# A change to a kernel

A Trainium2 kernel in Tile. Each change is traced through the code before it is run; then its result is given, and at the end why.

## The inputs

From the reference program:

~~~python
kernel_name = 'mk_prb_d1_jaxref_r4_515a58'
~~~

The reference program's inputs, by name, type and shape:

~~~text
L0_attn_hidden_states: float32 [1, 2048, 512]
L0_attn_w_qkv: float32 [1536, 512]
L0_attn_w_o: float32 [512, 512]
L0_ffn_gate_W_packed: int32 [4096, 256]
L0_ffn_gate_scales: float32 [4096, 16]
L0_ffn_up_W_packed: int32 [4096, 256]
L0_ffn_up_scales: float32 [4096, 16]
L0_ffn_down_W_packed: int32 [512, 2048]
L0_ffn_down_scales: float32 [512, 128]
~~~

## The kernel

This version passes the check below.

~~~python
import math
from contextlib import ExitStack
import concourse.bass as bass
import concourse.tile as tile
from concourse import mybir
from concourse._compat import with_exitstack
from concourse.masks import make_causal_mask, make_identity
F16 = mybir.dt.float16
BF16 = mybir.dt.bfloat16
F32 = mybir.dt.float32
F32R = mybir.dt.float32r
I32 = mybir.dt.int32
AF = mybir.ActivationFunctionType
ALU = mybir.AluOpType
AX = mybir.AxisListType
PSUM = bass.MemoryType.PSUM
P = 128
S = 2048
H = 512
HEADS = 16
D = H // HEADS
NT = S // P
TB = 512
NTB = S // TB
NK = H // P
NOG = H // P
NP = HEADS // 2
FF = 4096
GN = 512
NG = FF // GN
NC = GN // P
EPS = 1e-5
MASKED = -3.0e38
GELU_A = math.sqrt(0.044715)
GELU_B = 0.7978845608028654
LEAD = 20
@with_exitstack
def block_kernel(
    ctx: ExitStack,
    tc: tile.TileContext,
    x: bass.AP,
    w_qk: bass.AP,
    w_v: bass.AP,
    w_o: bass.AP,
    packed: bass.AP,
    scales: bass.AP,
    out: bass.AP,
):
    nc = tc.nc
    const = ctx.enter_context(tc.tile_pool(name="const", bufs=1))
    res = ctx.enter_context(tc.tile_pool(name="res", bufs=1))
    ident = const.tile([P, P], F32, tag="ident", name="ident")
    make_identity(nc, ident)
    causal = const.tile([P, P], F32, tag="causal", name="causal")
    make_causal_mask(nc, causal, mask_val=MASKED)
    ident_h = const.tile([P, P], BF16, tag="ident_h", name="ident_h")
    nc.vector.tensor_copy(ident_h, ident)
    mask_qk = const.tile([P, P], BF16, tag="mask_qk", name="mask_qk")
    nc.vector.tensor_copy(mask_qk, causal)
    mask_kq = const.tile([P, P], BF16, tag="mask_kq", name="mask_kq")
    nc.gpsimd.memset(causal, 0.0)
    nc.gpsimd.affine_select(
        out=causal,
        in_=causal,
        compare_op=ALU.is_ge,
        fill=MASKED,
        base=0,
        pattern=[[1, P]],
        channel_multiplier=-1,
    )
    nc.vector.tensor_copy(mask_kq, causal)
    ones_h = const.tile([64, P], BF16, tag="ones_h", name="ones_h")
    nc.vector.memset(ones_h, 1.0)
    qscale = const.tile([P, 1], F32, tag="qscale", name="qscale")
    nc.vector.memset(qscale[:64], 1.0 / math.sqrt(D))
    nc.vector.memset(qscale[64:], 1.0)
    xnT = [res.tile([P, NK, TB], F32, tag=f"xnT{b}", name=f"xnT{b}") for b in range(NTB)]
    turn = [0]
    def evacuate(dst, src):
        turn[0] += 1
        if turn[0] % 2:
            nc.vector.tensor_copy(dst, src)
        else:
            nc.scalar.copy(dst, src)
    late_stack = ExitStack()
    late = late_stack.enter_context(tc.tile_pool(name="late", bufs=1, side="right"))
    aT = [late.tile([P, S], F32, tag=f"aT{og}", name=f"aT{og}") for og in range(NOG)]
    with (
        tc.manual_schedule(),
        tc.tile_pool(name="small", bufs=4) as small,
        tc.tile_pool(name="wa", bufs=2) as wa,
        tc.tile_pool(name="vals", bufs=1) as vals,
        tc.tile_pool(name="nat", bufs=2) as natp,
        tc.tile_pool(name="tops", bufs=4) as topsp,
        tc.tile_pool(name="neg", bufs=4) as negp,
        tc.tile_pool(name="ps_s", bufs=2, space=PSUM) as ps_s,
        tc.tile_pool(name="ps_t", bufs=2, space=PSUM) as ps_t,
        tc.tile_pool(name="ps_1", bufs=1, space=PSUM) as ps_1,
        tc.tile_pool(name="ps_av", bufs=1, space=PSUM) as ps_av,
        ExitStack() as attn,
    ):
        v = [vals.tile([P, 4, NP, 3, D], F32, tag=f"v{b}", name=f"v{b}") for b in range(NTB)]
        for b in range(NTB):
            nc.gpsimd.memset(v[b][:, :, :, 1, :], 1.0)
        parts = [vals.tile([P, 4, 64], BF16, tag=f"parts{i}", name=f"parts{i}") for i in range(2)]
        for i in range(2):
            nc.gpsimd.memset(parts[i], 0.0)
        def load_pair(p):
            w = wa.tile([P, NK, P], F32, tag="wqk", name=f"wqk{p}")
            nc.sync.dma_start(out=w, in_=w_qk[p].rearrange("p (k o) -> p k o", k=NK))
            return w
        begin = ExitStack()
        xp = begin.enter_context(tc.tile_pool(name="x", bufs=1))
        xnp = begin.enter_context(tc.tile_pool(name="xn", bufs=2))
        xs = []
        for t in range(NT):
            xt = xp.tile([P, H], F32, tag=f"x{t % 8}", name=f"x{t}")
            nc.sync.dma_start(out=xt, in_=x[t * P : (t + 1) * P, :])
            xs.append(xt)
            if t == 3:
                wqk_next = load_pair(0)
                wv = xp.tile([P, NK, H], F32, tag="wv", name="wv")
                nc.sync.dma_start(out=wv, in_=w_v.rearrange("p (k o) -> p k o", k=NK))
        def normalize(b):
            mv = small.tile([P, 4, 2], F32, tag="mv", name=f"mv{b}")
            for i in range(4):
                st = small.tile([P, 6], F32, tag="st", name=f"st{b}_{i}")
                nc.vector.bn_stats(st, xs[4 * b + i])
                nc.vector.bn_aggr(mv[:, i, :], st)
            ve = small.tile([P, 4], F32, tag="ve", name=f"ve{b}")
            nc.vector.tensor_scalar(ve, mv[:, :, 1], EPS, None, ALU.add)
            sd = small.tile([P, 4], F32, tag="sd", name=f"sd{b}")
            nc.scalar.activation(sd, ve, AF.Sqrt)
            q = small.tile([P, 4], F32, tag="q", name=f"q{b}")
            nc.vector.reciprocal(q, sd)
            nc.vector.tensor_tensor(q, q, ve, ALU.mult)
            nc.vector.tensor_tensor(q, q, sd, ALU.add)
            nc.vector.tensor_scalar(q, q, 0.5, None, ALU.mult)
            rstd = small.tile([P, 4], F32, tag="rstd", name=f"rstd{b}")
            nc.vector.reciprocal(rstd, q)
            for i in range(4):
                xn = xnp.tile([P, NK, 8, 16], F32, tag="xn", name=f"xn{b}_{i}")
                nc.vector.tensor_scalar(
                    xn,
                    xs[4 * b + i].rearrange("p (b r k) -> p k r b", b=16, r=8),
                    mv[:, i, 0:1],
                    rstd[:, i : i + 1],
                    ALU.subtract,
                    ALU.mult,
                )
                pt = ps_s.tile([P, NK, P], F32, tag="s", name=f"ptx{b}_{i}")
                for k in range(NK):
                    nc.tensor.transpose(
                        pt[:, k, :], xn[:, k].rearrange("p r b -> p (r b)"), ident
                    )
                evacuate(xnT[b][:, :, i * P : (i + 1) * P], pt)
        def project_values(t):
            ps = ps_s.tile([P, H], F32, tag="s", name=f"ps_v{t}")
            for k in range(NK):
                nc.tensor.matmul(
                    ps,
                    lhsT=xnT[t // 4][:, k, (t % 4) * P : (t % 4 + 1) * P],
                    rhs=wv[:, k, :],
                    start=(k == 0),
                    stop=(k == NK - 1),
                )
            evacuate(
                v[t // 4][:, t % 4, :, ::2, :],
                ps.rearrange("p (a h d) -> p a h d", a=NP, h=2),
            )
        for b in range(NTB):
            normalize(b)
            for i in range(4):
                project_values(4 * b + i)
        begin.close()
        q4p = attn.enter_context(tc.tile_pool(name="q4", bufs=14, reuse_waits="tile"))
        k4p = attn.enter_context(tc.tile_pool(name="k4", bufs=16, reuse_waits="tile"))
        probs = attn.enter_context(tc.tile_pool(name="probs", bufs=2, reuse_waits="tile"))
        sump = attn.enter_context(tc.tile_pool(name="sump", bufs=2, reuse_waits="tile"))
        q4, k4 = {}, {}
        def project_block(p, b):
            for h in range(2):
                q4[p, h, b] = q4p.tile([P, TB], F32R, tag="q4", name=f"q4_{p}_{h}_{b}")
                k4[p, h, b] = k4p.tile([P, TB], F32R, tag="k4", name=f"k4_{p}_{h}_{b}")
            w = wqk[p]
            ps = ps_1.tile([P, TB], F32, tag="ps1", name=f"ps_qk{p}_{b}")
            for k in range(NK):
                nc.tensor.matmul(
                    ps,
                    lhsT=w[:, k, :],
                    rhs=xnT[b][:, k, :],
                    start=(k == 0),
                    stop=(k == NK - 1),
                )
            hi = natp.tile([P, TB], F32R, tag="hi", name=f"hi{p}_{b}")
            nc.scalar.activation(hi, ps, AF.Copy, scale=qscale)
            lo = natp.tile([P, TB], F32R, tag="lo", name=f"lo{p}_{b}")
            nc.vector.scalar_tensor_tensor(
                lo, ps, qscale, hi.bitcast(F32), ALU.mult, ALU.subtract
            )
            for h in range(2):
                qr, kr = slice(D * h, D * (h + 1)), slice(64 + D * h, 64 + D * (h + 1))
                for i, (qpart, kpart) in enumerate(((hi, hi), (hi, lo), (lo, hi), (lo, lo))):
                    rows = slice(D * i, D * (i + 1))
                    nc.sync.dma_start(out=q4[p, h, b][rows].bitcast(F32), in_=qpart[qr].bitcast(F32))
                    nc.sync.dma_start(out=k4[p, h, b][rows].bitcast(F32), in_=kpart[kr].bitcast(F32))
        items = []
        for p in range(NP):
            items += [(p, qb) for qb in (range(NTB) if p % 2 == 0 else reversed(range(NTB)))]
        tops, negs = {}, {}
        def maxima(p, qb, i, c):
            if (p, qb) not in tops:
                tops[p, qb] = topsp.tile([P, 4, 2, NTB], F32, tag="tops", name=f"tops{p}_{qb}")
            top = tops[p, qb]
            w = TB if c < qb else (i + 1) * P
            for h in range(2):
                ps = ps_s.tile([P, TB], F32, tag="s", name=f"ps_s{p}_{qb}_{i}_{c}_{h}")
                nc.tensor.matmul(
                    ps[:, :w],
                    lhsT=q4[p, h, qb][:, i * P : (i + 1) * P],
                    rhs=k4[p, h, c][:, :w],
                    start=True,
                    stop=(c < qb),
                )
                if c == qb:
                    nc.tensor.matmul(
                        ps[:, w - P : w], lhsT=ident_h, rhs=mask_qk, start=False, stop=True
                    )
                nc.vector.tensor_reduce(top[:, i, h, c : c + 1], ps[:, :w], AX.X, ALU.max)
        def negate(p, qb):
            n = len(negs)
            negm = negp.tile([P, 4, 2], F32, tag="negm", name=f"negm{p}_{qb}")
            nc.vector.tensor_reduce(
                negm, tops[p, qb][:, :, :, : qb + 1], AX.X, ALU.max, negate=True
            )
            part = parts[n % 2].rearrange("p i (h w) -> p i h w", h=2)
            for j in range(3):
                nc.vector.tensor_copy(part[:, :, :, j], negm)
                if j < 2:
                    nc.vector.tensor_tensor(negm, negm, part[:, :, :, j], ALU.subtract)
            pt = ps_1.tile([64, TB], BF16, tag="ps1", name=f"pm{p}_{qb}")
            for i in range(4):
                nc.tensor.transpose(pt[:, i * P : (i + 1) * P], parts[n % 2][:, i, :], ident_h)
            negs[p, qb] = negp.tile([64, TB], BF16, tag="neg", name=f"neg{p}_{qb}")
            nc.vector.tensor_copy(negs[p, qb], pt)
        def exponentials(p, qb, kt):
            c0 = max(0, kt - 4 * qb) * P
            ps = ps_t.tile([P, 2, TB], F32, tag="t", name=f"ps_t{p}_{qb}_{kt}")
            for h in range(2):
                nc.tensor.matmul(
                    ps[:, h, c0:],
                    lhsT=k4[p, h, kt // 4][:, (kt % 4) * P : (kt % 4 + 1) * P],
                    rhs=q4[p, h, qb][:, c0:],
                    start=True,
                    stop=False,
                )
                if kt >= 4 * qb:
                    nc.tensor.matmul(
                        ps[:, h, c0 : c0 + P], lhsT=ident_h, rhs=mask_kq, start=False, stop=False
                    )
            for h in range(2):
                rows = slice(32 * h, 32 * h + 3)
                nc.tensor.matmul(
                    ps[:, h, c0:],
                    lhsT=ones_h[rows, :],
                    rhs=negs[p, qb][rows, c0:],
                    start=False,
                    stop=True,
                )
            prob = probs.tile([P, 2, TB], F32, tag="prob", name=f"prob{p}_{qb}_{kt}")
            nc.scalar.activation(prob[:, :, c0:], ps[:, :, c0:], AF.Exp)
            return prob
        avs = {}
        def attend(p, qb, kt, prob):
            if kt == 0:
                avs[p, qb] = ps_av.tile([P, TB], F32, tag="av", name=f"av{p}_{qb}")
            av = avs[p, qb]
            c0 = max(0, kt - 4 * qb) * P
            for h in range(2):
                vo = v[kt // 4][:, kt % 4, p].rearrange("p a d -> p (a d)")
                nc.tensor.matmul(
                    av[64 * h : 64 * (h + 1), c0:],
                    lhsT=vo[:, D * h : D * (h + 2)],
                    rhs=prob[:, h, c0:],
                    start=(kt == 0),
                    stop=(kt == 4 * qb + 3),
                )
            if kt == 4 * qb + 3:
                sums = sump.tile([P, TB], F32, tag="sums", name=f"sums{p}_{qb}")
                for h in range(2):
                    j = 2 * (p % 2) + h
                    rows = slice(D * j, D * (j + 1))
                    nc.scalar.copy(sums[rows], av[D * (1 + h) : D * (2 + h)])
                for h in range(2):
                    j = 2 * (p % 2) + h
                    rows = slice(D * j, D * (j + 1))
                    nc.vector.reciprocal(sums[rows], sums[rows])
                    nc.vector.tensor_tensor(
                        aT[p // 2][rows, qb * TB : (qb + 1) * TB],
                        av[96 * h : 96 * h + D],
                        sums[rows],
                        ALU.mult,
                    )
        ones = [(p, qb, i, c) for p, qb in items for i in range(4) for c in range(qb + 1)]
        twos = [(p, qb, kt) for p, qb in items for kt in range(4 * qb + 4)]
        left = {(p, qb): 4 * (qb + 1) for p, qb in items}
        wqk = {0: wqk_next}
        def first(n):
            p, qb, i, c = ones[n]
            maxima(p, qb, i, c)
            left[p, qb] -= 1
            if left[p, qb] == 0:
                negate(p, qb)
        for b in range(NTB):
            project_block(0, b)
        wqk[1] = load_pair(1)
        for n in range(LEAD):
            first(n)
        held = None
        for n, (p, qb, kt) in enumerate(twos):
            prob = exponentials(p, qb, kt)
            if n + LEAD < len(ones):
                first(n + LEAD)
            if held is not None:
                attend(*held)
            held = (p, qb, kt, prob)
            own = n % 40
            if p + 1 < NP and own in (2, 4, 6, 8):
                project_block(p + 1, own // 2 - 1)
                if own == 8 and p + 2 < NP:
                    wqk[p + 2] = load_pair(p + 2)
        attend(*held)
    accp = ctx.enter_context(tc.tile_pool(name="acc", bufs=1, reuse_waits="tile"))
    stage = ctx.enter_context(tc.tile_pool(name="stage", bufs=1, reuse_waits="tile"))
    wp = ctx.enter_context(tc.tile_pool(name="w", bufs=2, reuse_waits="tile"))
    tp = ctx.enter_context(tc.tile_pool(name="deq", bufs=1, reuse_waits="tile"))
    wop = late_stack.enter_context(
        tc.tile_pool(name="wo", bufs=1, side="right", reuse_waits="tile")
    )
    ps_g = ctx.enter_context(tc.tile_pool(name="ps_g", bufs=2, space=PSUM))
    ps_u = ctx.enter_context(tc.tile_pool(name="ps_u", bufs=2, space=PSUM))
    ps_o = ctx.enter_context(tc.tile_pool(name="ps_o", bufs=4, space=PSUM))
    def load_group(g):
        pk = stage.tile([P, 3, 2 * GN], I32, tag="pk", name=f"pk{g}")
        nc.sync.dma_start(out=pk, in_=packed[g].rearrange("p (m w) -> p m w", m=3))
        sc = stage.tile([P, 3, GN], F32, tag="sc", name=f"sc{g}")
        for r in range(8):
            nc.sync.dma_start(
                out=sc[16 * r : 16 * (r + 1)], in_=scales[g].rearrange("b (m w) -> b m w", m=3)
            )
        return pk, sc
    staged = load_group(0)
    wo = [wop.tile([P, H], F32, tag=f"wo{og}", name=f"wo{og}") for og in range(NOG)]
    for og in range(NOG):
        nc.sync.dma_start(out=wo[og], in_=w_o[og])
    acc = [accp.tile([P, H], F32, tag=f"acc{t}", name=f"acc{t}") for t in range(NT)]
    for t in range(NT):
        nc.sync.dma_start(out=acc[t], in_=x[t * P : (t + 1) * P, :])
    for t in range(NT):
        po = ps_o.tile([P, H], F32, tag="o", name=f"po{t}")
        for og in range(NOG):
            nc.tensor.matmul(
                po,
                lhsT=aT[og][:, t * P : (t + 1) * P],
                rhs=wo[og],
                start=(og == 0),
                stop=(og == NOG - 1),
            )
        nc.vector.tensor_tensor(acc[t], acc[t], po, ALU.add)
    late_stack.close()
    ip = ctx.enter_context(tc.tile_pool(name="inter", bufs=2, side="right", reuse_waits="tile"))
    ep = ctx.enter_context(tc.tile_pool(name="elem", bufs=3, side="right", reuse_waits="tile"))
    def dequantize(g, m, staged):
        pk, sc = staged
        words = pk[:, m, :]
        n = 2 * GN
        code = tp.tile([P, n], I32, tag="sign", name=f"code{g}_{m}")
        nc.vector.tensor_scalar(code, words, 0xFF, None, ALU.bitwise_and)
        spread = tp.tile([P, n], I32, tag="spread", name=f"spread{g}_{m}")
        nc.vector.scalar_tensor_tensor(
            spread, code, 12, code, ALU.logical_shift_left, ALU.bitwise_or
        )
        y = tp.tile([P, n], I32, tag="y", name=f"y{g}_{m}")
        nc.vector.tensor_scalar(
            y, spread, 9, 0x0E000E00, ALU.logical_shift_left, ALU.bitwise_and
        )
        nc.vector.tensor_scalar(y, y, 0x40004000, None, ALU.bitwise_or)
        sign = tp.tile([P, n], I32, tag="sign", name=f"sign{g}_{m}")
        nc.vector.tensor_scalar(
            sign, spread, 12, 0x80008000 - (1 << 32), ALU.logical_shift_left, ALU.bitwise_and
        )
        y16 = y.bitcast(F16)
        mag = tp.tile([P, n], I32, tag="mag", name=f"mag{g}_{m}")
        mag16 = mag.bitcast(F16)
        nc.vector.tensor_scalar(mag16, y16, 4.0, -4.0, ALU.min, ALU.add)
        nc.vector.tensor_tensor(mag16, mag16, y16, ALU.add)
        nc.vector.tensor_tensor(mag, mag, sign, ALU.bitwise_or)
        w = wp.tile([P, NK, GN], F32, tag=f"w{m}", name=f"w{g}_{m}")
        codes = mag16.rearrange("p (c n nib) -> p c n nib", c=2, nib=2)
        for c in range(2):
            for nib in range(2):
                nc.vector.scalar_tensor_tensor(
                    w[:, 2 * c + nib, :], codes[:, c, :, nib], 0.25, sc[:, m, :], ALU.mult, ALU.mult
                )
        return w
    def gate_and_up(g, b, ws):
        inter = ip.tile([P, NC, TB], F32, tag="inter", name=f"inter{g}_{b}")
        for c in range(NC):
            cols = slice(c * P, (c + 1) * P)
            pg = ps_g.tile([P, TB], F32, tag="g", name=f"pg{g}_{b}_{c}")
            pu = ps_u.tile([P, TB], F32, tag="u", name=f"pu{g}_{b}_{c}")
            for ps, w in ((pg, ws[0]), (pu, ws[1])):
                for k in range(NK):
                    nc.tensor.matmul(
                        ps,
                        lhsT=w[:, k, cols],
                        rhs=xnT[b][:, k, :],
                        start=(k == 0),
                        stop=(k == NK - 1),
                    )
            e = ep.tile([P, TB], F32, tag="e", name=f"e{g}_{b}_{c}")
            nc.scalar.activation(e, pg, AF.Square, scale=GELU_A)
            nc.vector.scalar_tensor_tensor(e, e, 1.0, pg, ALU.add, ALU.mult)
            th = ep.tile([P, TB], F32, tag="th", name=f"th{g}_{b}_{c}")
            nc.scalar.activation(th, e, AF.Tanh, scale=GELU_B)
            nc.vector.scalar_tensor_tensor(th, th, 1.0, pg, ALU.add, ALU.mult)
            nc.vector.scalar_tensor_tensor(inter[:, c, :], th, 0.5, pu, ALU.mult, ALU.mult)
        return inter
    def down(g, b, inter, w):
        for i in range(4):
            t = 4 * b + i
            po = ps_o.tile([P, H], F32, tag="o", name=f"pd{g}_{t}")
            for c in range(NC):
                nc.tensor.matmul(
                    po,
                    lhsT=inter[:, c, i * P : (i + 1) * P],
                    rhs=w[:, c, :],
                    start=(c == 0),
                    stop=(c == NC - 1),
                )
            nc.vector.tensor_tensor(acc[t], acc[t], po, ALU.add)
            if g == NG - 1:
                nc.sync.dma_start(out=out[t * P : (t + 1) * P, :], in_=acc[t])
    ws = [dequantize(0, m, staged) for m in range(3)]
    held = None
    for g in range(NG):
        coming = []
        if g + 1 < NG:
            staged = load_group(g + 1)
        for b in range(NTB):
            inter = gate_and_up(g, b, ws)
            if held is not None:
                down(*held)
            held = (g, b, inter, ws[2])
            if g + 1 < NG and b < 3:
                coming.append(dequantize(g + 1, b, staged))
        if g + 1 < NG:
            ws = coming
    down(*held)
def _arranged(a):
    import numpy as np
    x = np.asarray(a["L0_attn_hidden_states"]).reshape(S, H)
    w = np.asarray(a["L0_attn_w_qkv"])
    w_qk = w[: 2 * H].reshape(2, NP, 2 * D, 16, 8, 4)
    w_qk = w_qk.transpose(1, 4, 3, 5, 0, 2).reshape(NP, P, NK * P)
    w_v = w[2 * H :].reshape(H, 16, 8, 4).transpose(2, 1, 3, 0).reshape(P, NK * H)
    w_o = np.asarray(a["L0_attn_w_o"]).T.reshape(NOG, P, H)
    def wide(w):
        w = np.asarray(w).reshape(NG, 16, 8, 4, 16, 8, 2)
        return w.transpose(0, 5, 4, 6, 3, 2, 1).reshape(NG, P, 2 * GN)
    def wide_scales(s):
        return np.asarray(s).reshape(NG, 16, 8, 4, 16).transpose(0, 4, 3, 2, 1).reshape(NG, 16, GN)
    wd = np.asarray(a["L0_ffn_down_W_packed"]).reshape(H, NG, 16, 8, 2)
    wd = wd.transpose(1, 3, 2, 4, 0).reshape(NG, P, 2 * H)
    sd = np.asarray(a["L0_ffn_down_scales"]).reshape(H, NG, 16).transpose(1, 2, 0)
    packed = np.concatenate(
        [wide(a["L0_ffn_gate_W_packed"]), wide(a["L0_ffn_up_W_packed"]), wd], axis=2
    )
    scales = np.concatenate(
        [wide_scales(a["L0_ffn_gate_scales"]), wide_scales(a["L0_ffn_up_scales"]), sd], axis=2
    )
    named = {
        "x": x, "w_qk": w_qk, "w_v": w_v, "w_o": w_o, "packed": packed, "scales": scales
    }
    return {n: np.ascontiguousarray(v) for n, v in named.items()}
def kernel(**inputs):
    import concourse.bacc as bacc
    from concourse.bass_utils import run_bass_kernel_spmd
    arrays = _arranged(inputs)
    nc = bacc.Bacc("TRN2", target_bir_lowering=False, num_devices=1)
    args = [
        nc.dram_tensor(n, v.shape, mybir.dt.from_np(v.dtype), kind="ExternalInput").ap()
        for n, v in arrays.items()
    ]
    out = nc.dram_tensor("out", (S, H), F32, kind="ExternalOutput").ap()
    with tile.TileContext(nc) as tc:
        block_kernel(tc, *args, out)
    r = run_bass_kernel_spmd(nc, [arrays], core_ids=[0])
    return r.results[0]["out"].reshape(1, S, H)
~~~

## The check

Each version is built for the chip and then run in the instruction-level simulator with its race detector on. The run must end, and the outputs must be finite and agree with the reference within bounds. A version can fail by a data race, a semaphore race, a deadlock, NaN or inf, wrong values, a read of memory that it has not written, or a refusal by the build. The simulator fills memory that was never written with NaN and refuses most reads of bytes that still belong to an earlier tile. Tile gives a tile its slot at its first write; tiles of one tag take their slots in the order in which the code first writes them, while other ready work may be reordered; a deadlock over slots is found when the kernel is built. The race detector takes semaphore waits and drains, with what follows from them, as order. Queue order serves between TensorE's matmuls and transposes, except in the row-tile case below; on another engine it does not order a compute instruction's write after an earlier compute instruction's read, whatever the distance. It also counts as data races, when nothing orders them, two engines on one PSUM bank and 32-partition quadrant, reads included; two matmuls from different row tiles of one tiling mode into one bank and quadrant; and two Pool instructions in which different Q7 cores both read or both write the same 16 partitions, the cores being counted from each operand's start partition. A wait on an engine's compute instruction covers its earlier compute instructions. Most reads of SBUF or PSUM bytes last written under another tensor's name are refused, padding included.

## Change 1, to the kernel above

~~~diff
--- before.py
+++ after.py
@@ -33,7 +33,7 @@
 MASKED = -3.0e38
 GELU_A = math.sqrt(0.044715)
 GELU_B = 0.7978845608028654
-LEAD = 20
+STEPS = NTB * (NTB + 1) * 2
 @with_exitstack
 def block_kernel(
     ctx: ExitStack,
@@ -51,37 +51,26 @@
     res = ctx.enter_context(tc.tile_pool(name="res", bufs=1))
     ident = const.tile([P, P], F32, tag="ident", name="ident")
     make_identity(nc, ident)
-    causal = const.tile([P, P], F32, tag="causal", name="causal")
-    make_causal_mask(nc, causal, mask_val=MASKED)
-    ident_h = const.tile([P, P], BF16, tag="ident_h", name="ident_h")
-    nc.vector.tensor_copy(ident_h, ident)
-    mask_qk = const.tile([P, P], BF16, tag="mask_qk", name="mask_qk")
-    nc.vector.tensor_copy(mask_qk, causal)
-    mask_kq = const.tile([P, P], BF16, tag="mask_kq", name="mask_kq")
-    nc.gpsimd.memset(causal, 0.0)
+    mask_qk = const.tile([P, P], F32, tag="mask_qk", name="mask_qk")
+    make_causal_mask(nc, mask_qk, mask_val=MASKED)
+    mask_kq = const.tile([P, P], F32, tag="mask_kq", name="mask_kq")
+    nc.gpsimd.memset(mask_kq, 0.0)
     nc.gpsimd.affine_select(
-        out=causal,
-        in_=causal,
+        out=mask_kq,
+        in_=mask_kq,
         compare_op=ALU.is_ge,
         fill=MASKED,
         base=0,
         pattern=[[1, P]],
         channel_multiplier=-1,
     )
-    nc.vector.tensor_copy(mask_kq, causal)
-    ones_h = const.tile([64, P], BF16, tag="ones_h", name="ones_h")
+    ident_h = const.tile([P, P], BF16, tag="ident_h", name="ident_h")
+    nc.vector.tensor_copy(ident_h, ident)
+    ones_h = const.tile([P, P], BF16, tag="ones_h", name="ones_h")
     nc.vector.memset(ones_h, 1.0)
-    qscale = const.tile([P, 1], F32, tag="qscale", name="qscale")
-    nc.vector.memset(qscale[:64], 1.0 / math.sqrt(D))
-    nc.vector.memset(qscale[64:], 1.0)
+    ones = const.tile([P, D], F32, tag="ones", name="ones")
+    nc.vector.memset(ones, 1.0)
     xnT = [res.tile([P, NK, TB], F32, tag=f"xnT{b}", name=f"xnT{b}") for b in range(NTB)]
-    turn = [0]
-    def evacuate(dst, src):
-        turn[0] += 1
-        if turn[0] % 2:
-            nc.vector.tensor_copy(dst, src)
-        else:
-            nc.scalar.copy(dst, src)
     late_stack = ExitStack()
     late = late_stack.enter_context(tc.tile_pool(name="late", bufs=1, side="right"))
     aT = [late.tile([P, S], F32, tag=f"aT{og}", name=f"aT{og}") for og in range(NOG)]
@@ -90,176 +79,120 @@
         tc.tile_pool(name="small", bufs=4) as small,
         tc.tile_pool(name="wa", bufs=2) as wa,
         tc.tile_pool(name="vals", bufs=1) as vals,
-        tc.tile_pool(name="nat", bufs=2) as natp,
+        tc.tile_pool(name="qk", bufs=8) as qkp,
         tc.tile_pool(name="tops", bufs=4) as topsp,
-        tc.tile_pool(name="neg", bufs=4) as negp,
-        tc.tile_pool(name="ps_s", bufs=2, space=PSUM) as ps_s,
+        tc.tile_pool(name="neg", bufs=8) as negp,
+        tc.tile_pool(name="probs", bufs=3) as probs,
+        tc.tile_pool(name="sums", bufs=5) as sump,
+        tc.tile_pool(name="ps_s", bufs=1, space=PSUM) as ps_s,
         tc.tile_pool(name="ps_t", bufs=2, space=PSUM) as ps_t,
         tc.tile_pool(name="ps_1", bufs=1, space=PSUM) as ps_1,
         tc.tile_pool(name="ps_av", bufs=1, space=PSUM) as ps_av,
-        ExitStack() as attn,
     ):
-        v = [vals.tile([P, 4, NP, 3, D], F32, tag=f"v{b}", name=f"v{b}") for b in range(NTB)]
-        for b in range(NTB):
-            nc.gpsimd.memset(v[b][:, :, :, 1, :], 1.0)
-        parts = [vals.tile([P, 4, 64], BF16, tag=f"parts{i}", name=f"parts{i}") for i in range(2)]
-        for i in range(2):
+        v = [vals.tile([P, 4, H], F32, tag=f"v{b}", name=f"v{b}") for b in range(NTB)]
+        parts = [vals.tile([P, 4, P], BF16, tag=f"parts{i}", name=f"parts{i}") for i in range(4)]
+        for i in range(4):
             nc.gpsimd.memset(parts[i], 0.0)
-        def load_pair(p):
-            w = wa.tile([P, NK, P], F32, tag="wqk", name=f"wqk{p}")
-            nc.sync.dma_start(out=w, in_=w_qk[p].rearrange("p (k o) -> p k o", k=NK))
+        def load_qk(og):
+            w = wa.tile([P, NK, 2, P], F32, tag="wqk", name=f"wqk{og}")
+            nc.sync.dma_start(out=w, in_=w_qk[og].rearrange("p (k a o) -> p k a o", k=NK, a=2))
             return w
-        begin = ExitStack()
-        xp = begin.enter_context(tc.tile_pool(name="x", bufs=1))
-        xnp = begin.enter_context(tc.tile_pool(name="xn", bufs=2))
-        xs = []
-        for t in range(NT):
-            xt = xp.tile([P, H], F32, tag=f"x{t % 8}", name=f"x{t}")
-            nc.sync.dma_start(out=xt, in_=x[t * P : (t + 1) * P, :])
-            xs.append(xt)
-            if t == 3:
-                wqk_next = load_pair(0)
-                wv = xp.tile([P, NK, H], F32, tag="wv", name="wv")
-                nc.sync.dma_start(out=wv, in_=w_v.rearrange("p (k o) -> p k o", k=NK))
-        def normalize(b):
-            mv = small.tile([P, 4, 2], F32, tag="mv", name=f"mv{b}")
-            for i in range(4):
-                st = small.tile([P, 6], F32, tag="st", name=f"st{b}_{i}")
-                nc.vector.bn_stats(st, xs[4 * b + i])
-                nc.vector.bn_aggr(mv[:, i, :], st)
-            ve = small.tile([P, 4], F32, tag="ve", name=f"ve{b}")
-            nc.vector.tensor_scalar(ve, mv[:, :, 1], EPS, None, ALU.add)
-            sd = small.tile([P, 4], F32, tag="sd", name=f"sd{b}")
-            nc.scalar.activation(sd, ve, AF.Sqrt)
-            q = small.tile([P, 4], F32, tag="q", name=f"q{b}")
-            nc.vector.reciprocal(q, sd)
-            nc.vector.tensor_tensor(q, q, ve, ALU.mult)
-            nc.vector.tensor_tensor(q, q, sd, ALU.add)
-            nc.vector.tensor_scalar(q, q, 0.5, None, ALU.mult)
-            rstd = small.tile([P, 4], F32, tag="rstd", name=f"rstd{b}")
-            nc.vector.reciprocal(rstd, q)
-            for i in range(4):
-                xn = xnp.tile([P, NK, 8, 16], F32, tag="xn", name=f"xn{b}_{i}")
-                nc.vector.tensor_scalar(
-                    xn,
-                    xs[4 * b + i].rearrange("p (b r k) -> p k r b", b=16, r=8),
-                    mv[:, i, 0:1],
-                    rstd[:, i : i + 1],
-                    ALU.subtract,
-                    ALU.mult,
-                )
-                pt = ps_s.tile([P, NK, P], F32, tag="s", name=f"ptx{b}_{i}")
-                for k in range(NK):
-                    nc.tensor.transpose(
-                        pt[:, k, :], xn[:, k].rearrange("p r b -> p (r b)"), ident
-                    )
-                evacuate(xnT[b][:, :, i * P : (i + 1) * P], pt)
-        def project_values(t):
-            ps = ps_s.tile([P, H], F32, tag="s", name=f"ps_v{t}")
+        qT, kT = {}, {}
+        def project(og, b, which):
+            w = wqk[og]
+            ps = ps_1.tile([P, TB], F32, tag="ps1", name=f"ps_qk{og}_{b}_{which}")
             for k in range(NK):
                 nc.tensor.matmul(
                     ps,
-                    lhsT=xnT[t // 4][:, k, (t % 4) * P : (t % 4 + 1) * P],
-                    rhs=wv[:, k, :],
-                    start=(k == 0),
-                    stop=(k == NK - 1),
-                )
-            evacuate(
-                v[t // 4][:, t % 4, :, ::2, :],
-                ps.rearrange("p (a h d) -> p a h d", a=NP, h=2),
-            )
-        for b in range(NTB):
-            normalize(b)
-            for i in range(4):
-                project_values(4 * b + i)
-        begin.close()
-        q4p = attn.enter_context(tc.tile_pool(name="q4", bufs=14, reuse_waits="tile"))
-        k4p = attn.enter_context(tc.tile_pool(name="k4", bufs=16, reuse_waits="tile"))
-        probs = attn.enter_context(tc.tile_pool(name="probs", bufs=2, reuse_waits="tile"))
-        sump = attn.enter_context(tc.tile_pool(name="sump", bufs=2, reuse_waits="tile"))
-        q4, k4 = {}, {}
-        def project_block(p, b):
-            for h in range(2):
-                q4[p, h, b] = q4p.tile([P, TB], F32R, tag="q4", name=f"q4_{p}_{h}_{b}")
-                k4[p, h, b] = k4p.tile([P, TB], F32R, tag="k4", name=f"k4_{p}_{h}_{b}")
-            w = wqk[p]
-            ps = ps_1.tile([P, TB], F32, tag="ps1", name=f"ps_qk{p}_{b}")
-            for k in range(NK):
-                nc.tensor.matmul(
-                    ps,
-                    lhsT=w[:, k, :],
+                    lhsT=w[:, k, which, :],
                     rhs=xnT[b][:, k, :],
                     start=(k == 0),
                     stop=(k == NK - 1),
                 )
-            hi = natp.tile([P, TB], F32R, tag="hi", name=f"hi{p}_{b}")
-            nc.scalar.activation(hi, ps, AF.Copy, scale=qscale)
-            lo = natp.tile([P, TB], F32R, tag="lo", name=f"lo{p}_{b}")
-            nc.vector.scalar_tensor_tensor(
-                lo, ps, qscale, hi.bitcast(F32), ALU.mult, ALU.subtract
-            )
-            for h in range(2):
-                qr, kr = slice(D * h, D * (h + 1)), slice(64 + D * h, 64 + D * (h + 1))
-                for i, (qpart, kpart) in enumerate(((hi, hi), (hi, lo), (lo, hi), (lo, lo))):
-                    rows = slice(D * i, D * (i + 1))
-                    nc.sync.dma_start(out=q4[p, h, b][rows].bitcast(F32), in_=qpart[qr].bitcast(F32))
-                    nc.sync.dma_start(out=k4[p, h, b][rows].bitcast(F32), in_=kpart[kr].bitcast(F32))
+            t = qkp.tile([P, TB], F32, tag=f"qk{which}", name=f"qk{which}_{og}_{b}")
+            (qT, kT)[which][og, b] = t
+            if which == 0:
+                nc.scalar.activation(t, ps, AF.Copy, scale=1.0 / math.sqrt(D))
+            else:
+                nc.scalar.copy(t, ps)
         items = []
         for p in range(NP):
             items += [(p, qb) for qb in (range(NTB) if p % 2 == 0 else reversed(range(NTB)))]
+        units = [(p, qb, i, c) for p, qb in items for i in range(4) for c in range(qb + 1)]
+        steps = [(p, qb, kt) for p, qb in items for kt in range(4 * qb + 4)]
+        left = {(p, qb): 4 * (qb + 1) for p, qb in items}
         tops, negs = {}, {}
-        def maxima(p, qb, i, c):
+        def rows_of(p, h):
+            j = 2 * (p % 2) + h
+            return slice(D * j, D * (j + 1))
+        def score_rows(n):
+            p, qb, i, c = units[n]
+            ps = ps_s.tile([P, 2, TB], F32, tag="s", name=f"ps_s{n}")
+            w = TB if c < qb else (i + 1) * P
+            for h in range(2):
+                rows = rows_of(p, h)
+                nc.tensor.matmul(
+                    ps[:, h, :w],
+                    lhsT=qT[p // 2, qb][rows, i * P : (i + 1) * P],
+                    rhs=kT[p // 2, c][rows, :w],
+                    start=True,
+                    stop=True,
+                )
+            return ps
+        def mask(diag, by):
+            nc.vector.tensor_tensor(diag, diag, by.unsqueeze(1).to_broadcast([P, 2, P]), ALU.add)
+        def maxima(n, ps):
+            p, qb, i, c = units[n]
             if (p, qb) not in tops:
                 tops[p, qb] = topsp.tile([P, 4, 2, NTB], F32, tag="tops", name=f"tops{p}_{qb}")
-            top = tops[p, qb]
             w = TB if c < qb else (i + 1) * P
-            for h in range(2):
-                ps = ps_s.tile([P, TB], F32, tag="s", name=f"ps_s{p}_{qb}_{i}_{c}_{h}")
-                nc.tensor.matmul(
-                    ps[:, :w],
-                    lhsT=q4[p, h, qb][:, i * P : (i + 1) * P],
-                    rhs=k4[p, h, c][:, :w],
-                    start=True,
-                    stop=(c < qb),
-                )
-                if c == qb:
-                    nc.tensor.matmul(
-                        ps[:, w - P : w], lhsT=ident_h, rhs=mask_qk, start=False, stop=True
-                    )
-                nc.vector.tensor_reduce(top[:, i, h, c : c + 1], ps[:, :w], AX.X, ALU.max)
-        def negate(p, qb):
-            n = len(negs)
+            if c == qb:
+                diag = ps[:, :, w - P : w]
+                mask(diag, mask_qk)
+            nc.vector.tensor_reduce(tops[p, qb][:, i, :, c], ps[:, :, :w], AX.X, ALU.max)
+            left[p, qb] -= 1
+            if left[p, qb] == 0:
+                split(n, p, qb)
+        due = []
+        def split(n, p, qb):
             negm = negp.tile([P, 4, 2], F32, tag="negm", name=f"negm{p}_{qb}")
             nc.vector.tensor_reduce(
                 negm, tops[p, qb][:, :, :, : qb + 1], AX.X, ALU.max, negate=True
             )
-            part = parts[n % 2].rearrange("p i (h w) -> p i h w", h=2)
+            buf = parts[2 * (p % 2) + len(negs) % 2]
+            part = buf.rearrange("p i (h w) -> p i h w", h=4)[:, :, 2 * (p % 2) : 2 * (p % 2) + 2]
             for j in range(3):
                 nc.vector.tensor_copy(part[:, :, :, j], negm)
                 if j < 2:
                     nc.vector.tensor_tensor(negm, negm, part[:, :, :, j], ALU.subtract)
-            pt = ps_1.tile([64, TB], BF16, tag="ps1", name=f"pm{p}_{qb}")
+            due.append((n + 3, p, qb, buf))
+        def rows_from_parts():
+            _, p, qb, buf = due.pop(0)
+            pt = ps_1.tile([P, TB], BF16, tag="ps1", name=f"pm{p}_{qb}")
             for i in range(4):
-                nc.tensor.transpose(pt[:, i * P : (i + 1) * P], parts[n % 2][:, i, :], ident_h)
-            negs[p, qb] = negp.tile([64, TB], BF16, tag="neg", name=f"neg{p}_{qb}")
+                nc.tensor.transpose(pt[:, i * P : (i + 1) * P], buf[:, i, :], ident_h)
+            negs[p, qb] = negp.tile([P, TB], BF16, tag="neg", name=f"neg{p}_{qb}")
             nc.vector.tensor_copy(negs[p, qb], pt)
-        def exponentials(p, qb, kt):
+        def score_cols(n):
+            p, qb, kt = steps[n]
             c0 = max(0, kt - 4 * qb) * P
-            ps = ps_t.tile([P, 2, TB], F32, tag="t", name=f"ps_t{p}_{qb}_{kt}")
+            ps = ps_t.tile([P, 2, TB], F32, tag="t", name=f"ps_t{n}")
             for h in range(2):
+                rows = rows_of(p, h)
                 nc.tensor.matmul(
                     ps[:, h, c0:],
-                    lhsT=k4[p, h, kt // 4][:, (kt % 4) * P : (kt % 4 + 1) * P],
-                    rhs=q4[p, h, qb][:, c0:],
+                    lhsT=kT[p // 2, kt // 4][rows, (kt % 4) * P : (kt % 4 + 1) * P],
+                    rhs=qT[p // 2, qb][rows, c0:],
                     start=True,
                     stop=False,
                 )
-                if kt >= 4 * qb:
-                    nc.tensor.matmul(
-                        ps[:, h, c0 : c0 + P], lhsT=ident_h, rhs=mask_kq, start=False, stop=False
-                    )
+            return ps
+        def subtract(n, ps):
+            p, qb, kt = steps[n]
+            c0 = max(0, kt - 4 * qb) * P
             for h in range(2):
-                rows = slice(32 * h, 32 * h + 3)
+                first = rows_of(p, h).start
+                rows = slice(first, first + 3)
                 nc.tensor.matmul(
                     ps[:, h, c0:],
                     lhsT=ones_h[rows, :],
@@ -267,69 +200,157 @@
                     start=False,
                     stop=True,
                 )
-            prob = probs.tile([P, 2, TB], F32, tag="prob", name=f"prob{p}_{qb}_{kt}")
+        def exponentials(n, ps):
+            p, qb, kt = steps[n]
+            c0 = max(0, kt - 4 * qb) * P
+            prob = probs.tile([P, 2, TB], F32, tag="prob", name=f"prob{n}")
+            if kt >= 4 * qb:
+                mask(ps[:, :, c0 : c0 + P], mask_kq)
             nc.scalar.activation(prob[:, :, c0:], ps[:, :, c0:], AF.Exp)
             return prob
-        avs = {}
-        def attend(p, qb, kt, prob):
+        avs, sums = {}, {}
+        def attend(n, prob):
+            p, qb, kt = steps[n]
             if kt == 0:
                 avs[p, qb] = ps_av.tile([P, TB], F32, tag="av", name=f"av{p}_{qb}")
             av = avs[p, qb]
             c0 = max(0, kt - 4 * qb) * P
-            for h in range(2):
-                vo = v[kt // 4][:, kt % 4, p].rearrange("p a d -> p (a d)")
-                nc.tensor.matmul(
-                    av[64 * h : 64 * (h + 1), c0:],
-                    lhsT=vo[:, D * h : D * (h + 2)],
-                    rhs=prob[:, h, c0:],
+            for h in range(4):
+                head = 2 * p + h % 2
+                nc.tensor.matmul(
+                    av[D * h : D * (h + 1), c0:],
+                    lhsT=v[kt // 4][:, kt % 4, D * head : D * (head + 1)] if h < 2 else ones,
+                    rhs=prob[:, h % 2, c0:],
                     start=(kt == 0),
                     stop=(kt == 4 * qb + 3),
                 )
             if kt == 4 * qb + 3:
-                sums = sump.tile([P, TB], F32, tag="sums", name=f"sums{p}_{qb}")
-                for h in range(2):
-                    j = 2 * (p % 2) + h
-                    rows = slice(D * j, D * (j + 1))
-                    nc.scalar.copy(sums[rows], av[D * (1 + h) : D * (2 + h)])
-                for h in range(2):
-                    j = 2 * (p % 2) + h
-                    rows = slice(D * j, D * (j + 1))
-                    nc.vector.reciprocal(sums[rows], sums[rows])
-                    nc.vector.tensor_tensor(
-                        aT[p // 2][rows, qb * TB : (qb + 1) * TB],
-                        av[96 * h : 96 * h + D],
-                        sums[rows],
-                        ALU.mult,
+                og, half = p // 2, slice(64 * (p % 2), 64 * (p % 2 + 1))
+                if p % 2 == 0:
+                    sums[og, qb] = sump.tile([P, TB], F32, tag="sums", name=f"sums{og}_{qb}")
+                nc.scalar.copy(aT[og][half, qb * TB : (qb + 1) * TB], av[:64])
+                nc.scalar.copy(sums[og, qb][half], av[64:])
+                if p % 2 == 1:
+                    invert.extend((og, qb, i) for i in range(4))
+        invert = []
+        def normalize_attention():
+            og, qb, i = invert.pop(0)
+            part = sums[og, qb][:, i * P : (i + 1) * P]
+            nc.vector.reciprocal(part, part)
+            dst = aT[og][:, qb * TB + i * P : qb * TB + (i + 1) * P]
+            nc.gpsimd.tensor_tensor(dst, dst, part, ALU.mult)
+        wqk = {0: None}
+        with (
+            tc.tile_pool(name="x", bufs=1) as xp,
+            tc.tile_pool(name="xn", bufs=2) as xnp,
+        ):
+            xs = []
+            for t in range(NT):
+                xt = xp.tile([P, H], F32, tag=f"x{t % 8}", name=f"x{t}")
+                nc.sync.dma_start(out=xt, in_=x[t * P : (t + 1) * P, :])
+                xs.append(xt)
+                if t == 3:
+                    wqk[0] = load_qk(0)
+                    wv = xp.tile([P, NK, H], F32, tag="wv", name="wv")
+                    nc.sync.dma_start(out=wv, in_=w_v.rearrange("p (k o) -> p k o", k=NK))
+            wqk[1] = load_qk(1)
+            mvs, rstds = {}, {}
+            def statistics(b):
+                mv = small.tile([P, 4, 2], F32, tag="mv", name=f"mv{b}")
+                for i in range(4):
+                    st = small.tile([P, 6], F32, tag="st", name=f"st{b}_{i}")
+                    nc.vector.bn_stats(st, xs[4 * b + i])
+                    nc.vector.bn_aggr(mv[:, i, :], st)
+                ve = small.tile([P, 4], F32, tag="ve", name=f"ve{b}")
+                nc.vector.tensor_scalar(ve, mv[:, :, 1], EPS, None, ALU.add)
+                sd = small.tile([P, 4], F32, tag="sd", name=f"sd{b}")
+                nc.scalar.activation(sd, ve, AF.Sqrt)
+                q = small.tile([P, 4], F32, tag="q", name=f"q{b}")
+                nc.vector.reciprocal(q, sd)
+                nc.vector.tensor_tensor(q, q, ve, ALU.mult)
+                nc.vector.tensor_tensor(q, q, sd, ALU.add)
+                nc.vector.tensor_scalar(q, q, 0.5, None, ALU.mult)
+                rstd = small.tile([P, 4], F32, tag="rstd", name=f"rstd{b}")
+                nc.vector.reciprocal(rstd, q)
+                mvs[b], rstds[b] = mv, rstd
+            def normalize(b, i):
+                xn = xnp.tile([P, NK, 8, 16], F32, tag="xn", name=f"xn{b}_{i}")
+                nc.vector.tensor_scalar(
+                    xn,
+                    xs[4 * b + i].rearrange("p (b r k) -> p k r b", b=16, r=8),
+                    mvs[b][:, i, 0:1],
+                    rstds[b][:, i : i + 1],
+                    ALU.subtract,
+                    ALU.mult,
+                )
+                pt = ps_t.tile([P, 2, TB], F32, tag="t", name=f"ptx{b}_{i}")
+                for k in range(NK):
+                    nc.tensor.transpose(
+                        pt[:, 0, k * P : (k + 1) * P], xn[:, k].rearrange("p r b -> p (r b)"), ident
                     )
-        ones = [(p, qb, i, c) for p, qb in items for i in range(4) for c in range(qb + 1)]
-        twos = [(p, qb, kt) for p, qb in items for kt in range(4 * qb + 4)]
-        left = {(p, qb): 4 * (qb + 1) for p, qb in items}
-        wqk = {0: wqk_next}
-        def first(n):
-            p, qb, i, c = ones[n]
-            maxima(p, qb, i, c)
-            left[p, qb] -= 1
-            if left[p, qb] == 0:
-                negate(p, qb)
-        for b in range(NTB):
-            project_block(0, b)
-        wqk[1] = load_pair(1)
-        for n in range(LEAD):
-            first(n)
-        held = None
-        for n, (p, qb, kt) in enumerate(twos):
-            prob = exponentials(p, qb, kt)
-            if n + LEAD < len(ones):
-                first(n + LEAD)
-            if held is not None:
-                attend(*held)
-            held = (p, qb, kt, prob)
-            own = n % 40
-            if p + 1 < NP and own in (2, 4, 6, 8):
-                project_block(p + 1, own // 2 - 1)
-                if own == 8 and p + 2 < NP:
-                    wqk[p + 2] = load_pair(p + 2)
-        attend(*held)
+                nc.scalar.copy(
+                    xnT[b][:, :, i * P : (i + 1) * P],
+                    pt[:, 0].rearrange("p (k t) -> p k t", k=NK),
+                )
+            def project_values(t):
+                ps = ps_av.tile([P, H], F32, tag="av", name=f"ps_v{t}")
+                for k in range(NK):
+                    nc.tensor.matmul(
+                        ps,
+                        lhsT=xnT[t // 4][:, k, (t % 4) * P : (t % 4 + 1) * P],
+                        rhs=wv[:, k, :],
+                        start=(k == 0),
+                        stop=(k == NK - 1),
+                    )
+                nc.scalar.copy(v[t // 4][:, t % 4, :], ps)
+            statistics(0)
+            for i in range(4):
+                normalize(0, i)
+            done = 0
+            for b in range(NTB):
+                if b + 1 < NTB:
+                    statistics(b + 1)
+                project(0, b, 0)
+                if b + 1 < NTB:
+                    normalize(b + 1, 0)
+                project(0, b, 1)
+                for i in range(4):
+                    if i > 0 and b + 1 < NTB:
+                        normalize(b + 1, i)
+                    for n in range(done, done + b + 1):
+                        if due and n >= due[0][0]:
+                            rows_from_parts()
+                        ps = score_rows(n)
+                        if n == done:
+                            project_values(4 * b + i)
+                        maxima(n, ps)
+                    done += b + 1
+        pending = []
+        for n, (p, qb, kt) in enumerate(steps):
+            og, own = p // 2, n % (2 * STEPS)
+            if due and n + STEPS >= due[0][0]:
+                rows_from_parts()
+            ps = score_cols(n)
+            ahead = n + STEPS < len(units)
+            if ahead:
+                ps_max = score_rows(n + STEPS)
+            subtract(n, ps)
+            if len(pending) == 2:
+                attend(*pending.pop(0))
+            prob = exponentials(n, ps)
+            if ahead:
+                maxima(n + STEPS, ps_max)
+            pending.append((n, prob))
+            if invert:
+                normalize_attention()
+            if og + 1 < NOG and own % 4 == 0 and 4 <= own <= 32:
+                project(og + 1, own // 8 if own % 8 else own // 8 - 1, (own // 4) % 2)
+            if own == 36 and og + 2 < NOG:
+                wqk[og + 2] = load_qk(og + 2)
+        while pending:
+            attend(*pending.pop(0))
+        while invert:
+            normalize_attention()
     accp = ctx.enter_context(tc.tile_pool(name="acc", bufs=1, reuse_waits="tile"))
     stage = ctx.enter_context(tc.tile_pool(name="stage", bufs=1, reuse_waits="tile"))
     wp = ctx.enter_context(tc.tile_pool(name="w", bufs=2, reuse_waits="tile"))
@@ -349,27 +370,6 @@
                 out=sc[16 * r : 16 * (r + 1)], in_=scales[g].rearrange("b (m w) -> b m w", m=3)
             )
         return pk, sc
-    staged = load_group(0)
-    wo = [wop.tile([P, H], F32, tag=f"wo{og}", name=f"wo{og}") for og in range(NOG)]
-    for og in range(NOG):
-        nc.sync.dma_start(out=wo[og], in_=w_o[og])
-    acc = [accp.tile([P, H], F32, tag=f"acc{t}", name=f"acc{t}") for t in range(NT)]
-    for t in range(NT):
-        nc.sync.dma_start(out=acc[t], in_=x[t * P : (t + 1) * P, :])
-    for t in range(NT):
-        po = ps_o.tile([P, H], F32, tag="o", name=f"po{t}")
-        for og in range(NOG):
-            nc.tensor.matmul(
-                po,
-                lhsT=aT[og][:, t * P : (t + 1) * P],
-                rhs=wo[og],
-                start=(og == 0),
-                stop=(og == NOG - 1),
-            )
-        nc.vector.tensor_tensor(acc[t], acc[t], po, ALU.add)
-    late_stack.close()
-    ip = ctx.enter_context(tc.tile_pool(name="inter", bufs=2, side="right", reuse_waits="tile"))
-    ep = ctx.enter_context(tc.tile_pool(name="elem", bufs=3, side="right", reuse_waits="tile"))
     def dequantize(g, m, staged):
         pk, sc = staged
         words = pk[:, m, :]
@@ -403,6 +403,32 @@
                     w[:, 2 * c + nib, :], codes[:, c, :, nib], 0.25, sc[:, m, :], ALU.mult, ALU.mult
                 )
         return w
+    with tc.manual_schedule():
+        wo = [wop.tile([P, H], F32, tag=f"wo{og}", name=f"wo{og}") for og in range(NOG)]
+        for og in range(NOG):
+            nc.sync.dma_start(out=wo[og], in_=w_o[og])
+        acc = [accp.tile([P, H], F32, tag=f"acc{t}", name=f"acc{t}") for t in range(NT)]
+        for t in range(NT):
+            nc.sync.dma_start(out=acc[t], in_=x[t * P : (t + 1) * P, :])
+            if t == 3:
+                staged = load_group(0)
+        ws = []
+        for t in range(NT):
+            po = ps_o.tile([P, H], F32, tag="o", name=f"po{t}")
+            for og in range(NOG):
+                nc.tensor.matmul(
+                    po,
+                    lhsT=aT[og][:, t * P : (t + 1) * P],
+                    rhs=wo[og],
+                    start=(og == 0),
+                    stop=(og == NOG - 1),
+                )
+            nc.vector.tensor_tensor(acc[t], acc[t], po, ALU.add)
+            if t % 4 == 1 and len(ws) < 3:
+                ws.append(dequantize(0, len(ws), staged))
+    late_stack.close()
+    ip = ctx.enter_context(tc.tile_pool(name="inter", bufs=2, side="right", reuse_waits="tile"))
+    ep = ctx.enter_context(tc.tile_pool(name="elem", bufs=3, side="right", reuse_waits="tile"))
     def gate_and_up(g, b, ws):
         inter = ip.tile([P, NC, TB], F32, tag="inter", name=f"inter{g}_{b}")
         for c in range(NC):
@@ -441,7 +467,6 @@
             nc.vector.tensor_tensor(acc[t], acc[t], po, ALU.add)
             if g == NG - 1:
                 nc.sync.dma_start(out=out[t * P : (t + 1) * P, :], in_=acc[t])
-    ws = [dequantize(0, m, staged) for m in range(3)]
     held = None
     for g in range(NG):
         coming = []
@@ -461,8 +486,8 @@
     import numpy as np
     x = np.asarray(a["L0_attn_hidden_states"]).reshape(S, H)
     w = np.asarray(a["L0_attn_w_qkv"])
-    w_qk = w[: 2 * H].reshape(2, NP, 2 * D, 16, 8, 4)
-    w_qk = w_qk.transpose(1, 4, 3, 5, 0, 2).reshape(NP, P, NK * P)
+    w_qk = w[: 2 * H].reshape(2, NOG, P, 16, 8, 4)
+    w_qk = w_qk.transpose(1, 4, 3, 5, 0, 2).reshape(NOG, P, NK * 2 * P)
     w_v = w[2 * H :].reshape(H, 16, 8, 4).transpose(2, 1, 3, 0).reshape(P, NK * H)
     w_o = np.asarray(a["L0_attn_w_o"]).T.reshape(NOG, P, H)
     def wide(w):
~~~

### Trace

1. The hunks, in order.
- Constants: `LEAD = 20` becomes `STEPS = NTB * (NTB + 1) * 2` = 40. Masks become F32 tiles, `ones_h` grows to 128 rows, `ones` [P, D] is new, `qscale` and `evacuate` go.
- Pools: `qk` bufs 8, `neg` 8, `probs` 3, `sums` 5, `ps_s` 1 slot of two banks. `v` loses its ones column; `parts` becomes four [P, 4, P] tiles.
- Q and K: `project` writes 128-row tiles of four heads; the hi/lo split and its DMAs go.
- Scores: K=32 matmuls on `rows_of(p, h)`, masks added by VectorE in PSUM, max rows transposed three units later.
- Attention: four 32-row outputs in `av`, sums by `ones`, division in `normalize_attention` on VectorE and GpSimd.
- Prologue and main loop are interleaved anew; `x` and `xn` pools are scoped.
- Output projection moves into a second `manual_schedule`, with `dequantize(0, ·)` inside. `w_qk` is rearranged on the host.

2. PSUM banks. `ps_s` 2, `ps_t` 2×2 = 4, `ps_1` 1, `ps_av` 1: eight, exactly full.

3. SBUF bytes per partition while `x` and `xn` are open: const 2176, xnT 32768, aT 32768, small 768, wa 8192, vals 36864, qk 32768, tops 512, neg 8448, probs 12288, sums 10240, x 24576, xn 4096. The sum is 206464. The limit is about 212,800, so about 6,300 remain. The earlier attention phase totalled 209056, so the new peak is also below a size that built.

4. Do two row tiles meet in one bank? In `score_rows`, `ps[:, h, :w]` is 2 KiB per h, so h=0 and h=1 write different banks. For p=0 the rows are 0:32 and 32:64; for p=1, 64:96 and 96:128. `subtract` uses `slice(first, first + 3)` with the same `first` as that h, so its row tile in the bank is that of the scores. When the slot passes from p=0 to p=1, VectorE or ScalarE has read the old tile, and the new write waits on that reader. This closes.

5. Are positions at 96 legal? Operands start at 96 for odd p, h=1, and `av[D * h : ...]` starts at 96 for h=3. The Trainium skill (TensorE: Matmul & The Clock Gate) gives tile positions 0/32/64/96 for both operands and output. K=3 at base 96 and M=32 at 96 stay within one strip.

6. Accumulation. `subtract` has `start=False` on the columns `c0:` that `score_cols` just opened with `start=True` in the same bank; nothing else is opened in that bank between. In `attend` the four groups share a bank but lie in four quadrants; the skill's PSUM page says groups in different quadrants are independent. All four have K=128, hence one row tile. kt=0 always has c0=0 and covers all 512 columns.

7. The VectorE mask: `mask(ps[:, :, c0 : c0 + P], mask_kq)` has one PSUM input, one SBUF input broadcast over the two heads, and F32 PSUM output, all legal. It comes after `subtract`, so no later matmul adds to it. The score plus -3.0e38 stays finite and Exp gives 0. `mask_kq` keeps query minus key >= 0, right for keys on partitions. `mask_qk` goes to the last 128 of w columns, the diagonal.

8. Max rows. `parts[i]` is zeroed whole. For p=1 the view selects h slots 2 and 3, so columns 64..66 and 96..98 are written; transposed they are rows 64..66 and 96..98, as `subtract` reads. Does `len(negs) % 2` pick a busy buffer? The shortest item has 4 units, and the transpose is due at n+3, so it precedes the next split. Unit 3 splits (0,0), emitted at unit 6. Unit 39 splits (0,3), due 42, emitted at step 2; step 24 reads it first. The last, unit 319, is due at 322, emitted at step 282; its first reader is step 316. Live `negs` never exceed the 8 slots.

9. Q/K slots. In one og, own runs 0..79. `project` fires at 4 (K, b=0), 8 (Q, b=0), 12 (K, b=1), ..., 28 (K, b=3), 32 (Q, b=3). Units of og+1 start at own 40. Eight slots per tag hold two ogs; og 2 starts at n=84 and takes slots of og 0, last read at step 79. `wqk[2]` loads at n=36 into the slot last read in the prologue; `wqk[3]` at n=116, after projection 1 ended at n=32. No reader comes after its slot's new writer.

10. Prologue. b=0 runs units 0..3, b=1 units 4..11, b=2 12..23, b=3 24..39, each after `project(0, b, ·)`. `normalize(b + 1, ·)` finishes before the next block. x8..x15 wait for readers of x0..x7; `load_qk(1)` queues behind them on SP but is first used at step 4, and normalizing blocks 0 and 1 needs only earlier loads. No cycle. `project_values` writes all 16 value tiles before the step loop.

11. `probs`: iteration n issues `attend(n-2)`, then writes prob n into the slot of n-3, attended at iteration n-1. In order. Reads start at the same c0 as writes, so stale columns are untouched.

12. `sums` slots. `sums[0,0]` is completed last: step 79, attended at n=81, then four slices at n=81..84. `sums[1,0]` takes the fifth slot at n=85; `sums[1,1]`, at n=93, may take the slot of `sums[0,0]`. Could the invert list lag? (0,1) is attended at n=77 and drains by 80, so no. Both halves are written, by even and odd p, before the full-height reciprocal.

13. Head matching. `av` rows 0:64 are heads 2p and 2p+1; rows 64:128 are their sums, since `prob[:, h % 2]` meets `ones`. Both are copied to the same `half`, so row 32j matches head 4og+j. The copies are 64 partitions starting at 0 or 64. `nc.gpsimd.tensor_tensor` has only SBUF operands and full height, so it avoids PSUM and keeps each Q7 core on its own partitions; Tile orders it after the VectorE reciprocal and ScalarE copy and before the output matmuls.

14. Host layout: `w_qk` is (og, r, b, k, a, o); `xn` is `p k r b` with partition (r b). `project` indexes `w[:, k, which, :]`. They agree.

15. Tail. `staged` exists at t=3 in trace, yet `if t % 4 == 1` runs in the following loop, so `dequantize` at t=1, 5, 9 finds it and `ws` reaches three. In `deq`, the second `sign` tile follows the last read of `code`. SP queues `wo`, acc 0..3, the group, then the rest, all into fresh slots. The pools are those open together before.

16. Weighing. The riskiest access is the base-96 K=3 matmul joining a K=32 group; `first = rows_of(p, h).start` keeps its row tile and bank. Next is the `sums` reuse, closed by the drain at n=84. What remains is whether the builder takes `unsqueeze(1).to_broadcast` and derived positions at 96, which the printed lines do not contradict. A pass is forecast.

Verdict before the run: it passes the check (chance of passing: 71 in 100).

### Result

The version passed the check. It also gave the right result on a Trainium2 chip.

## Why change 1 passed

A near version produced NaN or inf:

~~~text
NonfiniteError: dt.float32@ps_t0_796_set:[[1024, 128], [1, 1024]]_acted has 100 nonfinite elements, 0.0762939453125%
~~~

From that version to this one (the hunks that bear on the fault; 4 others are left out):

~~~diff
--- before.py
+++ after.py
@@ -52,6 +52,17 @@
     ident = const.tile([P, P], F32, tag="ident", name="ident")
     make_identity(nc, ident)
-    causal = const.tile([P, P], F32, tag="causal", name="causal")
-    make_causal_mask(nc, causal, mask_val=MASKED)
+    mask_qk = const.tile([P, P], F32, tag="mask_qk", name="mask_qk")
+    make_causal_mask(nc, mask_qk, mask_val=MASKED)
+    mask_kq = const.tile([P, P], F32, tag="mask_kq", name="mask_kq")
+    nc.gpsimd.memset(mask_kq, 0.0)
+    nc.gpsimd.affine_select(
+        out=mask_kq,
+        in_=mask_kq,
+        compare_op=ALU.is_ge,
+        fill=MASKED,
+        base=0,
+        pattern=[[1, P]],
+        channel_multiplier=-1,
+    )
     ident_h = const.tile([P, P], BF16, tag="ident_h", name="ident_h")
     nc.vector.tensor_copy(ident_h, ident)
@@ -129,4 +140,6 @@
                 )
             return ps
+        def mask(diag, by):
+            nc.vector.tensor_tensor(diag, diag, by.unsqueeze(1).to_broadcast([P, 2, P]), ALU.add)
         def maxima(n, ps):
             p, qb, i, c = units[n]
@@ -194,16 +205,7 @@
             c0 = max(0, kt - 4 * qb) * P
             prob = probs.tile([P, 2, TB], F32, tag="prob", name=f"prob{n}")
+            if kt >= 4 * qb:
+                mask(ps[:, :, c0 : c0 + P], mask_kq)
             nc.scalar.activation(prob[:, :, c0:], ps[:, :, c0:], AF.Exp)
-            if kt >= 4 * qb:
-                diag = prob[:, :, c0 : c0 + P]
-                nc.gpsimd.affine_select(
-                    out=diag,
-                    in_=diag,
-                    compare_op=ALU.is_ge,
-                    fill=0.0,
-                    base=0,
-                    pattern=[[0, 2], [1, P]],
-                    channel_multiplier=-1,
-                )
             return prob
         avs, sums = {}, {}
~~~

The easiest place to break is the diagonal block of `exponentials`. `negs` holds the negated maximum over allowed keys only, so the score of a masked future key can exceed that maximum without limit, and Exp of that difference can overflow. The line that prevents this is `mask(ps[:, :, c0 : c0 + P], mask_kq)`, placed before `nc.scalar.activation(prob[:, :, c0:], ps[:, :, c0:], AF.Exp)`. It adds -3.0e38, the sum stays finite, and Exp gives 0. The mask comes after `subtract`, so no matmul adds to it later.

The near version ran Exp on the unmasked block and only then zeroed `diag` with `affine_select` on GpSimd. Its message fits this: `ps_t0` matches the name `ps_t{n}` at step 0, where c0 = 0, so all 1024 columns of 128 partitions go through Exp. 100 of 131072 elements are 0.0762939453125%. The run stopped at the `_acted` values; a later fill of 0.0 would have removed any infinities in masked places, but came too late for the check. That the 100 elements lie in those masked places is likely; the message does not list them. The deciding rule, finite values on the way, comes from the check and the message. That Exp can overflow there follows from the code.

The trace in hindsight. Step 7 decided it: mask after `subtract`, then Exp of a finite value. It did not say that masking after Exp would overflow, and step 16 ranked the base-96 matmul and the `sums` reuse above this place. One false number is in step 3: "the earlier attention phase totalled 209056". The old pools add up to 209312: 2080 const, 65536 xnT and aT, 768 small, 4096 wa, 50176 vals, 8192 nat, 512 tops, 4224 neg, 28672 q4, 32768 k4, 8192 probs, 4096 sump. The conclusion there stands, since 206464 is still below it. The result settles step 16's open doubt: the builder took `unsqueeze(1).to_broadcast` and the positions at 96.

To carry over. When a softmax subtracts a maximum taken over allowed keys only, check that the mask reaches the scores before Exp; zeroing the result afterwards can leave an overflow on the way.
